# A change to a kernel

A Trainium2 kernel in raw Bass. Each change is traced through the code before it is run; then its result is given, and at the end why.

## The inputs

From the reference program:

~~~python
kernel_name = 'mk_flamingo_gated_d1_seqx_r2_9f6bb4'
~~~

The reference program's inputs, by name, type and shape:

~~~text
x: float32 [2, 2048, 512]
ctx_1024: float32 [2, 154, 512]
g_xattn: float32 [1]
g_ffn: float32 [1]
L0_xattn_wq: float32 [512, 1024]
L0_xattn_wk: float32 [512, 1024]
L0_xattn_wv: float32 [512, 1024]
L0_xattn_wo: float32 [1024, 512]
L0_xattn_bo: float32 [512]
L0_xattn_w1: float32 [512, 2048]
L0_xattn_b1: float32 [2048]
L0_xattn_w2: float32 [2048, 512]
L0_xattn_b2: float32 [512]
L0_xattn_ln1_g: float32 [512]
L0_xattn_ln1_b: float32 [512]
L0_xattn_ln2_g: float32 [512]
L0_xattn_ln2_b: float32 [512]
L0_ffn_Wg: float32 [8, 512]
L0_ffn_W1: float32 [8, 512, 2048]
L0_ffn_b1: float32 [8, 2048]
L0_ffn_W2: float32 [8, 2048, 512]
L0_ffn_b2: float32 [8, 512]
~~~

## The kernel

This version passes the check below. Parts that the changes do not touch are left out, as marked.

~~~python
from contextlib import ExitStack
import concourse.bass as bass
from concourse import mybir
F32 = mybir.dt.float32
F16 = mybir.dt.float16
I32 = mybir.dt.int32
U32 = mybir.dt.uint32
ALU = mybir.AluOpType
ACT = mybir.ActivationFunctionType
AX = mybir.AxisListType.X
P = 128
RSQRT_MAGIC = 1597463007.0
EPS = 1e-5
L2_FLOOR = 1e-24
WS = 256.0
XS = 64.0
HS = 32.0
QK_BACK = 1.0 / (WS * XS)
Y_BACK = 1.0 / (WS * HS)
RAW_RING = 4
DENSE_RING = 3
MW_RING = 4
class Chain:
    def __init__(self, eng, sem):
        self.eng, self.sem, self.n = eng, sem, 0
    def __call__(self, ins):
        self.n += 1
        ins.then_inc(self.sem, 1)
    def wait(self):
        if self.n:
            self.eng.wait_ge(self.sem, self.n)
    def reset(self):
        self.wait()
        if self.n:
            self.eng.sem_clear(self.sem)
        self.n = 0
DENSE = 8
SLOTS = 32
HALVES = 6
HALF_DENSE = 4
ITEMS = [(0, (0,)), (1, (0,)), (2, (0,)), (2, (1,)), (0, (1,)), (1, (1,))] + [(e, (0, 1)) for e in range(3, 8)]
PHASES = DENSE + len(ITEMS)
GROUPS = 8
STEPS = 8
AUX = {"A", "B", "C", "D", "E", "F", "G", "L", "pt", "k", "tt", "cp", "M"}
AUX_ACT = {"A", "B", "C", "D", "E", "G"}
START = (0, 6, 11, 16)
ROUTE = (11, 17, 22, 28)
FRONT = ("m0 m1 D0 E0 A1 N2 W0 W1 W2 W3 B1 W4 W5 W6 W7 C1 r0 r1 F0 D1 E1 A2 N3 u0 f0 Q2 B2 C2 F1 G0 D2 E2 A3 m2 f1 Q3 B3 C3 F2 G1 "
# ... lines 50 to 58 left out
        elif e[0] in "ru":
# ... lines 60 to 63 left out
def turn_tiles(i):
    return [2 * (i % 2), 2 * (i % 2) + 1] if i < HALVES else [0, 1, 2, 3]
# ... lines 66 to 73 left out
    def load(e, m, g, slot, *used):
        nonlocal ring
        order.append((e, m, ring))
        at.setdefault((g, slot), []).append(len(order) - 1)
        ring += 1
        for i in used:
            use[DENSE + i, m] = len(order) - 1
# ... lines 81 to 93 left out
def group_order(g):
    return [4, 5, 6, 7, 0, 1, 2, 3] if g == DENSE + 3 else list(range(GROUPS))
def phase_events(g):
    at = [[] for _ in range(SLOTS)]
    def put(p, *events):
        at[p] += events
    def lists(e, b, p):
        for n in range(4):
            put(p + n, ("O", e, b, n))
        put(p + 6, ("M", e, b))
# ... lines 104 to 208 left out
CONV, CONV_AT, CONV_USE = conversions()
def build(nc, t):
    x_d, ctx_d = t["x"], t["ctx_1024"]
    B, S, D = x_d.shape
    CTX = ctx_d.shape[1]
    INNER = t["L0_xattn_wq"].shape[1]
    MLP = t["L0_xattn_w1"].shape[1]
    E = t["L0_ffn_Wg"].shape[0]
    K = D // P
    CT = INNER // P
    FT = MLP // P
    HD = 64
    NT = B * S // P
    TB = S // P
    CHUNKS = NT // 4
    HALF = CHUNKS // 2
    TOPK = 256
    REST = CTX - P
# ... lines 227 to 229 left out
    z_rows = [nc.dram_tensor(f"z_scratch{b}", (S, 2 * D), F16, kind="Internal").ap() for b in range(B)]
    wp_rows = nc.dram_tensor("wp_scratch", (P, 8192), F16, kind="Internal").ap()
    W1_d, W2_d = t["L0_ffn_W1"], t["L0_ffn_W2"]
    PRO = prologue_schedule()
    PLAN = [phase_events(g) for g in range(PHASES)]
    def walk():
        for g in range(PHASES):
            for p in range(SLOTS):
                yield from PLAN[g][p]
    AUX_ORDER = [e for e in PRO if e[0] in AUX] + [e for e in walk() if e[0] in AUX]
    U = {e: n for n, e in enumerate(AUX_ORDER)}
    A = {e: n for n, e in enumerate(e for e in AUX_ORDER if e[0] in AUX_ACT)}
    PRO_BANK = {"A": ("ph", 0), "G": ("ph", 0), "F": ("ph", 1), "B": ("pa", 0), "C": ("pa", 1), "D": ("py", 2), "E": ("py", 3)}
    LISTS = [e for e in walk() if e[0] == "M"]
    LIST_AT = {e[1:]: n for n, e in enumerate(LISTS)}
# ... lines 245 to 247 left out
    def batches(g):
        return (0, 1) if g < DENSE else ITEMS[g - DENSE][1]
    def tokens(g):
        return 4 * P if len(batches(g)) == 2 else 2 * P
    def x_half(g):
        if g < DENSE:
            return g % 2, 0
        i = g - DENSE
        return (i // 2 % 2, 2 * P * (i % 2)) if i < HALVES else ((i + 1) % 2, 0)
    def y_banks(g):
        return [0, 1, 2, 3] if tokens(g) == 4 * P else turn_tiles(g - DENSE)
# ... lines 259 to 271 left out
    def staging(i):
        return (i // 2 % 2, i % 2) if i < HALVES else ((i + 1) % 2, None)
    PRE = [sum(len(turn_tiles(k)) for k in range(i)) for i in range(len(ITEMS) + 1)]
    RING_END = {}
# ... lines 276 to 280 left out
    with ExitStack() as ctx:
        def sb(name, shape, dt=F32):
            return ctx.enter_context(nc.sbuf_tensor("sb_" + name, shape, dt))
        def sem(name):
            return ctx.enter_context(nc.semaphore(name))
        WQP = sb("wq_wp0", [P, 4 * 4096], F16)
# ... lines 287 to 289 left out
        def cols(ap, at, n, k):
            return ap[:, at:at + n].rearrange("p (k n) -> p k n", k=k)
# ... lines 292 to 301 left out
        ARENA = sb("arena", [P, 4 * 2048])
# ... lines 303 to 308 left out
        QX = sb("qb_xh", [P, 3 * D])
        qb = QX[:, 0:2 * D].rearrange("p (h n) -> p h n", h=2)
        xh = QX[:, 2 * D:3 * D]
        xs = W2[:, 3 * 4096:4 * 4096].bitcast(F32).rearrange("p (j n) -> p j n", j=4)
        xn = sb("xn", [P, D])
        xT = sb("xT", [P, 2, K, P], F16)
        sq = sb("sq", [P, D])
        QREG = sb("qreg", [P, 2048])
# ... lines 317 to 319 left out
        HREG = sb("hreg", [P, 2048])
# ... lines 321 to 325 left out
        def two(c, j):
            return j % 2 if c == CHUNKS - 1 else 0
        def z_slot(c, j):
            return (z[:, 0, :], sq[:, :])[two(c, j)]
        def z_parts(c, j):
            return (z[:, 1, :], xn[:, :])[two(c, j)].bitcast(F16)
        def zT_slot(c, j):
            turned = zT[:, :, :].rearrange("p k n -> p (k n)").bitcast(F16).rearrange("p (h k n) -> p h k n", h=2, k=K)
            return (turned, xT[:, :, :, :])[two(c, j)]
        def z_turn(c, j):
            return 16 * (2 * c + j // 2 + 1)
# ... lines 337 to 346 left out
        PV = sb("wg_vals", [P, D])
# ... lines 348 to 382 left out
        trash = [PV[:, :].bitcast(mybir.dt.uint8), QX[:, 1024:1536].bitcast(mybir.dt.uint8)]
        x_parts = WP1[:, 4096:5120]
        q_parts = WP1[:, 5120:7168]
        n_parts = WP1[:, 7168:8192]
        onehot = QREG[:, :].bitcast(F16).rearrange("p (i n) -> p i n", i=TB)
        zg = xin[:, :, :].rearrange("p j n -> p (j n)").bitcast(F16).rearrange("p (j n) -> p j n", j=4)
        mraw = [WP1[:, i * 4096:(i + 1) * 4096].bitcast(F32) for i in range(2)]
        mw = [WQP[:, i * 4096:(i + 1) * 4096] for i in range(MW_RING)]
        def prob_of(b):
            return prob[:, b * TB:(b + 1) * TB, :]
        def out_tiles(i):
            a, h = staging(i)
            return [acc[a][:, n if h is None else 2 * h + n, :] for n in range(len(turn_tiles(i)))]
        py = ctx.enter_context(nc.psum_tensor("py", [P, 4, 512], F32))
        ph = ctx.enter_context(nc.psum_tensor("ph", [P, 2, 512], F32))
        pa = ctx.enter_context(nc.psum_tensor("pa", [P, 2, 512], F32))
        def bank_for(e):
            if e in PRO:
                name, q = PRO_BANK[e[0]]
                return {"ph": ph, "pa": pa, "py": py}[name][:, q, :]
            return pa[:, U[e] % 2, :]
# ... lines 404 to 432 left out
        xn_norm = sem("xn_normed")
# ... lines 434 to 438 left out
        sq_used = sem("sq_used")
        x_hi, x_lo, s_xT = sem("x_high"), sem("x_split"), sem("x_turned")
        q_hi, q_lo, s_qT = sem("q_high"), sem("q_split"), sem("q_turned")
        n_hi, n_lo, s_nT = sem("xn_high"), sem("xn_split"), sem("xn_turned")
        z_hi, z_lo = sem("z_high"), sem("z_split")
        s_zT = [sem(f"z_turned{j}") for j in range(2)]
        s_tT = [sem(f"token_turned{q}") for q in range(4)]
# ... lines 446 to 456 left out
        dve = sem("dve_chain")
# ... lines 458 to 478 left out
        def rows_of(w, k):
            return w[k * P:(k + 1) * P, :]
# ... lines 481 to 484 left out
        KV_PIECES, Q_PIECES = 2 * K, 3 * K
        def raw_view(i):
            return raw[i % RAW_RING]
# ... lines 488 to 492 left out
        def dense_view(i):
            r = draw[i % DENSE_RING]
            return r.rearrange("p (k n) -> p k n", k=K) if i % 2 == 0 else r
        def conv_up(n):
            e, m, r = CONV[n]
            if r is None:
                return [w1[i][:, :, m * 2 * P:(m + 1) * 2 * P] for i in range(2)]
            return [mw[r % MW_RING][:, i * 1024:(i + 1) * 1024].rearrange("p (k n) -> p k n", k=K) for i in range(2)]
        def conv_down(n):
            e, m, r = CONV[n]
            if r is None:
                return [w2[i][:, 2 * m:2 * m + 2, :] for i in range(2)]
            return [mw[r % MW_RING][:, 2048 + i * 1024:3072 + i * 1024].rearrange("p (f n) -> p f n", f=2) for i in range(2)]
        def raw_up(n):
            return mraw[n % 2][:, 0:1024].rearrange("p (k n) -> p k n", k=K)
        def raw_down(n):
            return mraw[n % 2][:, 1024:2048].rearrange("p (f n) -> p f n", f=2)
        def kv_list():
            out = []
            for name, *i in PRO:
                i = i[-1]
                if name == "c":
                    out += [(name, 0), (name, 1), (name, 2)]
                if name in ("K", "V"):
                    out += [(name, i, 0), (name, i, 1)]
                elif name in ("t", "m", "W"):
                    out.append((name, i))
            return out
        KV = {e: n for n, e in enumerate(kv_list())}
        def kv_at(e):
            return KV[e] % 4 if e[0] not in ("m", "W") else KV[e] % (4 if e[0] == "W" and e[1] >= 10 else 2)
# ... lines 524 to 532 left out
        KV_ACT = {e: n for n, e in enumerate(e for e in kv_list() if e[0] in ("t", "K", "W"))}
        def row0(c, j):
            return c * (4 * P) + j * P
        def b1m_of(e, f):
            return b1m[:, e * FT + f:e * FT + f + 1]
        def f_of(g, s):
            return 2 * group_order(g)[s // 2] + s % 2
        block = ctx.enter_context(nc.Block())
        @block.sync
        def _(sp):
            def load_piece(i):
                if i >= RAW_RING:
                    sp.wait_ge(raw_lo, i - RAW_RING + 1)
                sp.dma_start(raw_view(i), pieces[i][0]).then_inc(s_raw[i % RAW_RING], 16)
            def load_x(c, j):
                if c:
                    sp.wait_ge(x_used, 4 * c + j - 3)
                sp.dma_start(xin[:, j, :], x_rows[row0(c, j):row0(c, j) + P, :]).then_inc(s_x[j], 16)
            def load_dense(i):
                if i < DENSE_RING:
                    sp.wait_ge(kv_done, KV["t", i] + 1)
                else:
                    sp.wait_ge(dn_lo, i - DENSE_RING + 1)
                sp.dma_start(dense_view(i), dense[i][0]).then_inc(s_dn[i % DENSE_RING], 16)
# ... lines 557 to 605 left out
            def store_xa(c):
                for j in range(4):
                    sp.wait_ge(y_evac, EVAC[c, j])
                    sp.dma_start(out_rows[row0(c, j):row0(c, j) + P, :], acc[c % 2][:, j, :]).then_inc(s_out[c % 2][j], 16)
            def store_z(c, j):
                sp.wait_ge(z_lo, 4 * c + j + 1)
                at = row0(c % HALF, j)
                sp.dma_start(z_rows[c // HALF][at:at + P, :], z_parts(c, j)).then_inc(s_zst[j % 2], 16)
            def turn_z(c, j):
                if c == CHUNKS - 1 and j == 1:
                    sp.wait_ge(pe_aux, U["C", c, 3] + 1)
                elif c == CHUNKS - 1 and j > 1:
                    sp.wait_ge(pe_aux, U["L", c, j - 2] + 1)
                elif c or j:
                    n = 4 * c + j - 1
                    sp.wait_ge(pe_aux, U["L", n // 4, n % 4] + 1)
                sp.dma_start_transpose(out=zT_slot(c, j).rearrange("p h k n -> p (h k) n"),
                                       in_=z_parts(c, j)).then_inc(s_zT[j % 2], 16)
            def load_b2(i):
                if i >= 2:
                    sp.wait_ge(pre_done, PRE[i - 1])
                else:
                    sp.wait_ge(xh_ready, 4 * CHUNKS)
                e = ITEMS[i][0]
                sp.dma_start(mb2[i % 2], t["L0_ffn_b2"][e:e + 1, :].broadcast_to([P, D])).then_inc(s_mb2[i % 2], 16)
            def turn_x(c, j):
                n, before = 4 * (c - 1) + j, 4 * c + j - 1
                sp.wait_ge(x_lo, n + 1)
                sp.wait_ge(pe_aux, U["C", before // 4, before % 4] + 1)
                sp.dma_start_transpose(out=xT[:, :, :, :].rearrange("p h k n -> p (h k) n"), in_=x_parts).then_inc(s_xT, 16)
            def turn_q(c, j):
                n, before = 4 * (c - 1) + j, 4 * c + j - 1
                sp.wait_ge(q_lo, n + 1)
                sp.wait_ge(pe_aux, U["F", before // 4, before % 4] + 1)
                sp.dma_start_transpose(out=qT[:, :, :, :].rearrange("p h c n -> p (h c) n"), in_=q_parts).then_inc(s_qT, 16)
            def both_parts(buf):
                return ARENA[:, buf * 4096 + 2048:buf * 4096 + 4096].bitcast(F16).rearrange("p (k n) -> p k n", k=2 * K)
            def turn_xn(c, j):
                sp.wait_ge(n_lo, 4 * (c - 1) + j + 1)
                if c >= 2:
                    sp.wait_ge(h_ready, FT * (c - 1))
                sp.dma_start_transpose(out=both_parts(c % 2)[:, :, j * P:(j + 1) * P], in_=n_parts).then_inc(s_nT, 16)
            def turn_tokens(i, q):
                buf, at = x_half(DENSE + i)
                at += P * turn_tiles(i).index(q)
                sp.wait_ge(s_g[q], GATHERED[i, q])
                readers = [g for g in range(DENSE + i) if x_half(g)[0] == buf and 0 <= at - x_half(g)[1] < tokens(g)]
                sp.wait_ge(h_ready, FT * (readers[-1] + 1))
                sp.dma_start_transpose(out=both_parts(buf)[:, :, at:at + P], in_=zg[:, q, :]).then_inc(s_tT[q], 16)
# ... lines 655 to 692 left out
        def _(pool):
# ... lines 694 to 707 left out
            pool.iota(bits[:, 3:4], pattern=[[0, 1]], base=0, channel_multiplier=1,
                      allow_small_or_imprecise_dtypes=True).then_inc(s_pool0, 1)
            pool.iota(xh[:, 0:P].bitcast(I32), pattern=[[1, P]], base=P, channel_multiplier=-1,
                      allow_small_or_imprecise_dtypes=True).then_inc(s_pool0, 1)
            for i in (2, 3):
# ... lines 713 to 719 left out
            def norm_affine(c, j):
                pool.wait_ge(normed, 4 * c + j + 1)
                ch(pool.tensor_tensor(xh, xh, g1r, ALU.mult))
                ch.wait()
                pool.tensor_tensor(xh, xh, b1r, ALU.add).then_inc(xh_ready, 1)
            def add_bo(c, j):
                pool.wait_ge(q_made, 4 * c + j + 1)
                pool.tensor_tensor(qb[:, j % 2, :], qb[:, j % 2, :], bor, ALU.add).then_inc(qb_ready, 1)
            def x1_affine(c, j):
                a = acc[c % 2][:, j, :]
                pool.wait_ge(x_used, 4 * c + j + 1)
                pool.tensor_tensor(a, a, tb2r, ALU.add).then_inc(acc_ready, 1)
                pool.wait_ge(xn_norm, 4 * c + j + 1)
                ch(pool.tensor_tensor(xn[:, :], xn[:, :], g2r, ALU.mult))
                ch.wait()
                pool.tensor_tensor(xn[:, :], xn[:, :], b2r, ALU.add).then_inc(xn_ready, 1)
            def widen(b):
                pool.wait_ge(tk_prob, b + 1)
                if b:
                    pool.wait_ge(xn_ready, 4 * CHUNKS)
                else:
                    pool.wait_ge(s_wst, 16)
                for n in range(4):
                    pool.tensor_copy(rep[b][:, 512 * n:512 * n + 512].rearrange("p (t c e) -> p t c e", t=4, c=P // E),
                                     prob_of(b)[:, 4 * n:4 * n + 4, :].unsqueeze(2).broadcast_to([P, 4, P // E, E])
                                     ).then_inc(tk_wide, 1)
            def gather(i):
                e, of = ITEMS[i]
                pool.wait_ge(tk_ids, max(LIST_AT[e, b] for b in of) + 1)
                for s in range(2):
                    pool.wait_ge(s_zst[s], 32 * (HALF if of == (0,) else CHUNKS))
                for n, q in enumerate(turn_tiles(i)):
                    if i < 2:
                        pool.wait_ge(x_used, 4 * CHUNKS)
                    else:
                        before = max(k for k in range(i) if q in turn_tiles(k))
                        pool.wait_ge(s_tT[q], GATHERED[before, q])
                    at = 2 * of[0] + n
                    pool.indirect_dma_start(
                        out=zg[:, q, :], out_offset=None, in_=z_rows[at // 2][:, :],
                        in_offset=bass.IndirectOffsetOnAxis(ap=ids[:, e, at:at + 1], axis=0),
                        bounds_check=S - 1, oob_is_err=False).then_inc(s_g[q], 16)
            def scatter(i):
                e, of = ITEMS[i]
                if i == 0:
                    for j in range(4):
                        for k in range(2):
                            pool.wait_ge(s_out[k][j], 16 * HALF)
                for q in range(4):
                    if SCATTERED[i][q]:
                        pool.wait_ge(s_sc[q], 16 * SCATTERED[i][q])
                for n, (q, y) in enumerate(zip(turn_tiles(i), out_tiles(i))):
                    at = 2 * of[0] + n
                    pool.wait_ge(y_evac, EVAC[DENSE + i, y_banks(DENSE + i)[n]])
                    pool.indirect_dma_start(
                        out=out_rows[:, :], out_offset=bass.IndirectOffsetOnAxis(ap=rows_out[:, e, at:at + 1], axis=0),
                        in_=y, in_offset=None, bounds_check=B * S - 1, oob_is_err=True,
                        compute_op=ALU.add).then_inc(s_sc[q], 16)
            def gated_bias(i):
                a, h = staging(i)
                pool.wait_ge(s_mb2[i % 2], 16 * (i // 2 + 1))
                if i < 4 and h == 0:
                    for k in range(4):
                        pool.wait_ge(s_out[a][k], 16 * HALF)
                elif i >= 4:
                    for k in range(4):
                        pool.wait_ge(s_sc[k], 16 * SCATTERED[i - 1][k])
                e, of = ITEMS[i]
                pool.wait_ge(tk_ids, max(LIST_AT[e, b] for b in of) + 1)
                for n, y in enumerate(out_tiles(i)):
                    at = 2 * of[0] + n
                    pool.tensor_tensor(y, mb2[i % 2], gsb[:, e, at:at + 1].broadcast_to([P, D]), ALU.mult).then_inc(pre_done, 1)
            def event(name, *i):
                if name == "N":
                    norm_affine(*i)
                elif name == "pre":
                    gated_bias(*i)
                elif name == "Q":
                    add_bo(*i)
                elif name == ("F" if i[0] else "f"):
                    x1_affine(*i)
                elif name == "gather":
                    gather(*i)
                elif name == "px":
                    widen(*i)
            pool.wait_ge(s_crow, 2)
            norm_affine(0, 0)
            add_bo(0, 0)
            pool.wait_ge(pe_kv, KV["V", 2, 1] + 1)
            pool.memset(mT[:, :, :, :].rearrange("p b c n -> p (b c n)"), 0.0).then_inc(s_mz, 1)
            for e in PRO:
                if e[0] in ("N", "Q", "f") and e not in (("N", 0, 0), ("Q", 0, 0)):
                    event(*e)
            norm_affine(1, 0)
            add_bo(1, 0)
            for g in range(PHASES):
                for p in range(SLOTS):
                    for e in PLAN[g][p]:
                        event(*e)
                if g >= DENSE:
                    scatter(g - DENSE)
                ch.reset()
        @block.scalar
        def _(act):
            def piece_hi(i):
                act.wait_ge(s_raw[i % RAW_RING], 16 * (i // RAW_RING + 1))
                dst = pieces[i][1][0]
                act.activation(dst, raw_view(i), ACT.Copy, scale=WS).then_inc(raw_hi, 1)
            def dense_hi(i):
                act.wait_ge(s_dn[i % DENSE_RING], 16 * (i // DENSE_RING + 1))
                act.activation(dense[i][1][0], dense_view(i), ACT.Copy, scale=WS).then_inc(dn_hi, 1)
            def kv_piece(name, i):
# ... lines 832 to 836 left out
                elif name == "K":
                    for h in range(2):
                        act.wait_ge(pe_kv, KV[name, i, h] + 1)
                        if i or h:
                            act.wait_ge(kv_sq, 2 * i + h)
                        act.activation(xn[:, :], py[:, KV[name, i, h] % 4, :], ACT.Square).then_inc(act_kv, 1)
                elif name == "W":
                    act.wait_ge(pe_kv, KV[name, i] + 1)
                    act.activation(wp[i // CT][0][:, i % CT, :], py[:, kv_at((name, i)), :], ACT.Copy,
                                   scale=WS).then_inc(act_kv, 1)
            def aux_hi(e, dst, scale=1.0):
                src = bank_for(e)
                act.wait_ge(pe_aux, U[e] + 1)
                if len(dst.shape) == 3:
                    src = src.rearrange("p (k n) -> p k n", k=dst.shape[1])
                act.activation(dst, src, ACT.Copy, scale=scale).then_inc(act_aux, 1)
            def square(e, n):
                act.wait_ge(pe_aux, U[e] + 1)
                if n:
                    act.wait_ge(sq_used, n)
                act.activation(sq[:, :], bank_for(e), ACT.Square).then_inc(act_aux, 1)
            def event(e):
# ... lines 859 to 868 left out
                elif name == "a":
                    n = 4 * i[0] + i[1] - 4
                    act.wait_ge(xh_ready, n + 5)
                    act.wait_ge(s_xT if n else s_wst, 16 * max(n, 1))
                    act.activation(x_parts[:, 0:D], xh, ACT.Copy).then_inc(x_hi, 1)
                elif name == "d":
                    n = 4 * i[0] + i[1] - 4
# ... lines 876 to 878 left out
                elif name == "g":
                    n = 4 * i[0] + i[1] - 4
                    act.wait_ge(xn_ready, n + 5)
                    act.wait_ge(s_nT if n else s_wst, 16 * max(n, 1))
                    act.activation(n_parts[:, 0:D], xn[:, :], ACT.Copy).then_inc(n_hi, 1)
                elif name == "Z":
                    c, j = i
                    act.wait_ge(z_ready, 4 * c + j + 1)
                    if c == CHUNKS - 1 and j == 1:
                        act.wait_ge(n_lo, 4 * (CHUNKS - 1))
                    elif c or j:
                        n = 4 * c + j - (2 if c == CHUNKS - 1 and j > 1 else 1)
                        act.wait_ge(s_zst[n % 2], z_turn(n // 4, n % 4))
                        act.wait_ge(s_zT[n % 2], z_turn(n // 4, n % 4))
                    act.activation(z_parts(c, j)[:, 0:D], z_slot(c, j), ACT.Copy).then_inc(z_hi, 1)
                elif name == "ex":
                    act.wait_ge(tk_sub, i[0] + 1)
# ... lines 896 to 955 left out
        def _(v):
            ch = Chain(v, dve)
            TT, TS, STT = v.tensor_tensor, v.tensor_scalar, v.scalar_tensor_tensor
            def rsqrt(n, out):
                a, y, w = (nwt[:, i, 0:n] for i in range(3))
                ch.wait()
                ch(TS(y.bitcast(I32), a.bitcast(I32), -0.5, RSQRT_MAGIC, ALU.mult, ALU.add))
                for k in range(3):
                    ch.wait()
                    ch(TT(w, y, y, ALU.mult))
                    ch.wait()
                    ch(STT(w, w, -0.5, a, ALU.mult, ALU.mult))
                    ch.wait()
                    ch(STT(out if k == 2 else y, w, 1.5, y, ALU.add, ALU.mult))
                ch.wait()
            def piece_lo(i):
                v.wait_ge(raw_hi, i + 1)
                hi, lo = pieces[i][1]
                STT(lo, raw_view(i), WS, hi, ALU.mult, ALU.subtract).then_inc(raw_lo, 1)
            def dense_lo(i):
                v.wait_ge(dn_hi, i + 1)
                hi, lo = dense[i][1]
                STT(lo, dense_view(i), WS, hi, ALU.mult, ALU.subtract).then_inc(dn_lo, 1)
            def bank(src, like):
                return src.rearrange("p (k n) -> p k n", k=like.shape[1]) if len(like.shape) == 3 else src
            def aux_lo(e, hi, lo, scale=None):
                src = bank_for(e)
                v.wait_ge(act_aux, A[e] + 1)
                if scale is None:
                    TT(lo, bank(src, lo), hi, ALU.subtract).then_inc(aux_done, 1)
                else:
                    STT(lo, bank(src, lo), scale, hi, ALU.mult, ALU.subtract).then_inc(aux_done, 1)
            def sum_squares(e, h):
                v.wait_ge(act_aux, A[e] + 1)
                v.tensor_reduce(nwt[:, 0, 8 * h:8 * h + 8], sq[:, :].rearrange("p (h d) -> p h d", d=HD),
                                AX, ALU.add).then_inc(sq_used, 1)
            def normalise_heads(sums, n_sq, src, dst, scale, free):
                v.wait_ge(sums, n_sq)
                ch(TS(nwt[:, 0, :], nwt[:, 0, :], scale, L2_FLOOR * WS * XS * WS * XS * scale, ALU.mult, ALU.max))
                rsqrt(16, nwt[:, 1, :])
                for h in range(2):
                    TT(dst[h].rearrange("p (h d) -> p h d", d=HD),
                       src[h].rearrange("p (h d) -> p h d", d=HD),
                       nwt[:, 1, 8 * h:8 * h + 8].unsqueeze(2).broadcast_to([P, 8, HD]),
                       ALU.mult).then_inc(free, 1)
            def row_stats(c, j):
                if c == 1:
                    v.wait_ge(s_xs, 16)
                else:
                    v.wait_ge(s_x[j], (c + 1) * 16)
                ch(v.bn_stats(st[:, j, :], (xs if c == 1 else xin)[:, j, :]))
            def x_stats():
                ch.wait()
                for j in range(4):
                    ch(v.bn_aggr(mv[:, j, :], st[:, j, :]))
                ch.wait()
                ch(TS(nwt[:, 0, 0:4], mv[:, :, 1], EPS, None, ALU.add))
                rsqrt(4, stat[:, 1, :])
            def norm_stats():
                ch(TT(stat[:, 5, :], stat[:, 1, :], stat[:, 1, :], ALU.mult))
                ch.wait()
                ch(TT(stat[:, 5, :], stat[:, 5, :], mv[:, :, 1], ALU.mult))
                ch.wait()
                ch(TS(nwt[:, 0, 0:4], stat[:, 5, :], EPS, None, ALU.add))
                rsqrt(4, stat[:, 6, :])
                ch(STT(stat[:, 2, :], stat[:, 1, :], XS, stat[:, 6, :], ALU.mult, ALU.mult))
                ch.wait()
            def pair_stats(h):
                a, b = 2 * h, 2 * h + 2
                ch.wait()
                ch(TS(nwt[:, 0, 0:2], mv[:, a:b, 1], EPS, None, ALU.add))
                rsqrt(2, stat[:, 1, a:b])
                ch(TT(stat[:, 5, a:b], stat[:, 1, a:b], stat[:, 1, a:b], ALU.mult))
                ch.wait()
                ch(TT(stat[:, 5, a:b], stat[:, 5, a:b], mv[:, a:b, 1], ALU.mult))
                ch.wait()
                ch(TS(nwt[:, 0, 0:2], stat[:, 5, a:b], EPS, None, ALU.add))
                rsqrt(2, stat[:, 6, a:b])
                ch(STT(stat[:, 2, a:b], stat[:, 1, a:b], XS, stat[:, 6, a:b], ALU.mult, ALU.mult))
                ch.wait()
            def make_q(c, j):
                if j >= 2:
                    v.wait_ge(xn_norm, 4 * c + j - 1)
                TS(qb[:, j % 2, :], xin[:, j, :], mv[:, j, 0:1], stat[:, 1, j:j + 1], ALU.subtract,
                   ALU.mult).then_inc(q_made, 1)
            def norm_x(c, j):
                v.wait_ge(s_x[j], 16 * (c + 1))
                TS(xh, xin[:, j, :], mv[:, j, 0:1], stat[:, 2, j:j + 1], ALU.subtract,
                   ALU.mult).then_inc(normed, 1)
            def add_attention(e):
                _, c, j = e
                x1, a = qb[:, j % 2, :], acc[c % 2][:, j, :]
                v.wait_ge(pe_aux, U[e] + 1)
                v.wait_ge(qb_ready, 4 * c + j + 1)
                STT(x1, bank_for(e), QK_BACK, x1, ALU.mult, ALU.add).then_inc(aux_done, 1)
                v.wait_ge(aux_done, U[e] + 1)
                if c >= 2:
                    v.wait_ge(s_out[c % 2][j], 16 * (c // 2))
                STT(a, x1, gate[:, 2:3], xin[:, j, :], ALU.mult, ALU.add).then_inc(x_used, 1)
            def norm_attention(c, j):
                x1 = qb[:, j % 2, :]
                ch(v.bn_stats(st2[:, :], x1))
                ch.wait()
                ch(v.bn_aggr(mv2[:, :], st2[:, :]))
                ch.wait()
                a, y, w, a2 = nwt[:, 0, 0:1], nwt[:, 1, 0:1], nwt[:, 2, 0:1], nwt[:, 2, 1:2]
                ch(TS(a, mv2[:, 1:2], EPS, 1.0 / (XS * XS), ALU.add, ALU.mult))
                ch(TS(a2, mv2[:, 1:2], EPS, -0.5 / (XS * XS), ALU.add, ALU.mult))
                ch.wait()
                ch(TS(y.bitcast(I32), a.bitcast(I32), -0.5, RSQRT_MAGIC, ALU.mult, ALU.add))
                for k in range(3):
                    ch.wait()
                    ch(TS(w, y, a2, y, ALU.mult, ALU.mult))
                    ch.wait()
                    ch(TS(stat[:, 7, 0:1] if k == 2 else y, w, 1.5, y, ALU.add, ALU.mult))
                ch.wait()
                TS(xn[:, :], x1, mv2[:, 0:1], stat[:, 7, 0:1], ALU.subtract, ALU.mult).then_inc(xn_norm, 1)
            def x_part(c, j):
                n = 4 * (c - 1) + j
                v.wait_ge(x_hi, n + 1)
                TT(x_parts[:, D:2 * D], xh, x_parts[:, 0:D], ALU.subtract).then_inc(x_lo, 1)
            def q_part(c, j):
                n = 4 * (c - 1) + j
                v.wait_ge(q_hi, n + 1)
                TT(q_parts[:, INNER:2 * INNER], QREG[:, 0:INNER], q_parts[:, 0:INNER], ALU.subtract).then_inc(q_lo, 1)
            def xn_part(c, j):
                n = 4 * (c - 1) + j
                v.wait_ge(n_hi, n + 1)
                TT(n_parts[:, D:2 * D], xn[:, :], n_parts[:, 0:D], ALU.subtract).then_inc(n_lo, 1)
            def z_part(c, j):
                v.wait_ge(z_hi, 4 * c + j + 1)
                TT(z_parts(c, j)[:, D:2 * D], z_slot(c, j), z_parts(c, j)[:, 0:D], ALU.subtract).then_inc(z_lo, 1)
            def y_stats(c, j):
                v.wait_ge(y_evac, EVAC[c, j])
                ch(v.bn_stats(st[:, j, :], acc[c % 2][:, j, :]))
                ch.wait()
                ch(v.bn_aggr(mv3[:, j, :], st[:, j, :]))
            def y_deviations():
                ch.wait()
                ch(TS(nwt[:, 0, 0:4], mv3[:, :, 1], EPS, 1.0 / (XS * XS), ALU.add, ALU.mult))
                rsqrt(4, stat[:, 4, :])
            def make_z(c, j):
                if c == CHUNKS - 1 and j > 1:
                    v.wait_ge(z_lo, 4 * c + j - 1)
                elif (c or j) and not (c == CHUNKS - 1 and j == 1):
                    v.wait_ge(z_lo, 4 * c + j)
                TS(z_slot(c, j), acc[c % 2][:, j, :], mv3[:, j, 0:1], stat[:, 4, j:j + 1],
                   ALU.subtract, ALU.mult).then_inc(z_ready, 1)
            def shifted(b):
                n = U["L", HALF * b + HALF - 1, 3]
                v.wait_ge(aux_done, n + 1)
                lg = logit[:, b * TB:(b + 1) * TB, :]
                ch(v.tensor_reduce(smx[:, 0, :], lg, AX, ALU.max))
                ch.wait()
                TT(prob_of(b), lg, smx[:, 0, :].unsqueeze(2).broadcast_to([P, TB, E]),
                   ALU.subtract).then_inc(tk_sub, 1)
            def softmax(b):
                v.wait_ge(tk_exp, b + 1)
                ch(v.tensor_reduce(smx[:, 1, :], prob_of(b), AX, ALU.add))
                ch.wait()
                ch(v.reciprocal(smx[:, 0, :], smx[:, 1, :]))
                ch.wait()
                TT(prob_of(b), prob_of(b), smx[:, 0, :].unsqueeze(2).broadcast_to([P, TB, E]),
                   ALU.mult).then_inc(tk_prob, 1)
            T, cand, taken = (bits[:, i:i + 1] for i in range(3))
            def shift_of(k):
                return 4 * (STEPS - 1 - k)
            def compare(b, k):
                if k == 0:
                    v.wait_ge(aux_done, U["pt", b, 3] + 1)
                ch.wait()
                ch(TS(trash[b], rep[b], (cand if k else steps[:, 0:1]).bitcast(F32), None,
                      ALU.is_ge, ALU.add, accum_out=count[:, :]))
                ch.wait()
                TS(enough[:, 0:1], count[:, :], float(TOPK), None, ALU.is_ge).then_inc(tk_cnt, 1)
            def start_search(e):
                _, b, n = e
                v.wait_ge(pe_aux, U[e] + 1)
                if n == 0:
                    ch(v.memset(T, 0))
                v.tensor_copy(rep[b][:, 512 * n:512 * n + 512], bank_for(e)).then_inc(aux_done, 1)
            def search_step(e):
                _, b, k = e
                v.wait_ge(pe_aux, U[e] + 1)
                TS(taken, bank_for(e)[:, 0:1], -1.0, float(1 << shift_of(k)), ALU.add, ALU.mult).then_inc(aux_done, 1)
                v.wait_ge(aux_done, U[e] + 1)
                ch.wait()
                ch(TT(T, T, taken, ALU.bitwise_or))
                ch.wait()
                if k + 1 < STEPS:
                    ch(TT(cand, T, steps[:, k + 1:k + 2], ALU.bitwise_or))
            def by_tile(a):
                return a.rearrange("p (t e) -> p t e", t=TB)
            def mark(e):
# ... lines 1150 to 1152 left out
                T3 = by_tile(bank_for(e)[:, 0:P])
                TT(by_tile(masks[:, 0, :]), prob_of(b), T3, ALU.is_gt)
                TT(by_tile(masks[:, 1, :]), prob_of(b), T3, ALU.is_equal).then_inc(aux_done, 1)
                ch(v.tensor_copy(by_tile(vals[:, cs, 0]), tile_id[:, :].unsqueeze(2).broadcast_to([P, TB, E])))
                ch(TS(ps, prob_of(b).rearrange("p t e -> p (t e)"), 2.0 ** 14, None, ALU.mult))
                ch.wait()
                ch(v.tensor_copy(vals[:, cs, 1], ps))
                ch.wait()
                ch(TT(vals[:, cs, 2], ps, vals[:, cs, 1], ALU.subtract))
            def positions(e):
                b = e[1]
# ... lines 1164 to 1170 left out
                need3 = need[:, :].unsqueeze(1).broadcast_to([P, TB, E])
                ch(TT(by_tile(eqs), by_tile(pre[:, 1, :]), need3, ALU.is_lt))
                ch(TT(by_tile(pos[:, cs]), by_tile(pre[:, 1, :]), need3, ALU.min))
                ch.wait()
                ch(TT(eqs, eqs, masks[:, 1, :], ALU.mult))
                ch(TT(pos[:, cs], pos[:, cs], pre[:, 0, :], ALU.add))
                ch.wait()
                ch(TT(sel, eqs, masks[:, 0, :], ALU.add))
                ch.wait()
                ch(STT(pos[:, cs], pos[:, cs], 1.0, sel, ALU.add, ALU.mult))
# ... lines 1181 to 1183 left out
            def one_hots(e, b, n4):
                at = LIST_AT[e, b]
                if n4 == 0 and at:
                    v.wait_ge(pe_aux, U[LISTS[at - 1]] + 1)
                for n in range(4 * n4, 4 * n4 + 4):
                    c = (b * TB + n) * E + e
                    o = TS(onehot[:, n, :], iota16[:, :], pos[:, c:c + 1], None, ALU.is_equal)
                o.then_inc(tk_oh, 1)
            def lists_out(ev):
                _, e, b = ev
                v.wait_ge(pe_aux, U[ev] + 1)
                src = bank_for(ev)[:, 0:6].rearrange("p (h v) -> p h v", v=3)
                ch(v.tensor_copy(ids[:, e, 2 * b:2 * b + 2], src[:, :, 0]))
                ch(TS(rows_out[:, e, 2 * b:2 * b + 2], src[:, :, 0], float(b * S), None, ALU.add))
                v.tensor_copy(lists[:, :, :], src[:, :, 1:3]).then_inc(aux_done, 1)
                v.wait_ge(aux_done, U[ev] + 1)
                o = gs[:, e, 2 * b:2 * b + 2]
                ch(TT(o, lists[:, :, 0], lists[:, :, 1], ALU.add))
                ch.wait()
                ch(TS(o, o, 2.0 ** -14, gate[:, 5:6], ALU.mult, ALU.mult))
                ch.wait()
                TS(gsb[:, e, 2 * b:2 * b + 2], o, 1.0 / Y_BACK, None, ALU.mult).then_inc(tk_ids, 1)
            def event(e):
# ... lines 1207 to 1239 left out
                elif name == "G":
                    aux_lo(e, *(xnT[i[0] % 2][k][:, :, i[1] * P:(i[1] + 1) * P] for k in range(2)))
                elif name == "Y":
                    y_stats(*i)
                elif name == "y":
                    y_deviations()
                elif name == "Z":
                    make_z(*i)
                elif name == "L":
                    v.wait_ge(pe_aux, U[e] + 1)
                    v.tensor_reduce(logit[:, 4 * i[0] + i[1], :], bank_for(e)[:, 0:2 * E].rearrange("p (h e) -> p e h", h=2),
                                    AX, ALU.add).then_inc(aux_done, 1)
                elif name == "s1":
                    shifted(*i)
                elif name == "s2":
                    softmax(*i)
                elif name == "pt":
                    start_search(e)
                elif name == "kc":
                    compare(*i)
                elif name == "k":
                    search_step(e)
                elif name == "th":
                    v.tensor_copy(thrT, T.bitcast(F32).broadcast_to([P, P])).then_inc(tk_thr, 1)
                elif name == "tt":
                    mark(e)
                elif name == "cp":
                    positions(e)
                elif name == "O":
                    one_hots(*i)
                elif name == "M":
                    lists_out(e)
                elif name == "a":
                    x_part(*i)
                elif name == "d":
                    q_part(*i)
                elif name == "g":
                    xn_part(*i)
                elif name == "e":
                    z_part(*i)
                elif name == "v":
                    group_lo(*i)
            def split_hidden(g, s):
                n, i, N = g * FT + s, s % 2, tokens(g)
                v.wait_ge(h_high, n + 1)
                STT(hT[:, i, 1, 0:N], gf[:, i, 0:N], HS, hT[:, i, 0, 0:N], ALU.mult, ALU.subtract).then_inc(h_split, 1)
            def group_lo(n):
                v.wait_ge(mw_hi, 2 * n + 1)
                hi, lo = conv_up(n)
                STT(lo, raw_up(n), WS, hi, ALU.mult, ALU.subtract).then_inc(mw_lo, 1)
                v.wait_ge(mw_hi, 2 * n + 2)
                hi, lo = conv_down(n)
                STT(lo, raw_down(n), WS, hi, ALU.mult, ALU.subtract).then_inc(mw_lo, 1)
            def dense_out(c):
                v.wait_ge(s2_done, c * FT + FT)
                v.wait_ge(acc_ready, c * 4 + 4)
                for j in range(4):
                    STT(acc[c % 2][:, j, :], py[:, j, :], gate[:, 4:5], acc[c % 2][:, j, :],
                        ALU.mult, ALU.add).then_inc(y_evac, 1)
            def item_out(i):
                g = DENSE + i
                e, of = ITEMS[i]
                last = i == len(ITEMS) - 1
                for n, (q, y) in enumerate(zip(y_banks(g), out_tiles(i))):
                    at = 2 * of[0] + n
                    v.wait_ge(s2_done, g * FT + (FT - 1 + n if last else FT))
                    v.wait_ge(pre_done, PRE[i] + n + 1)
                    STT(y, py[:, q, :], gs[:, e, at:at + 1], y, ALU.mult, ALU.add).then_inc(y_evac, 1)
            v.wait_ge(s_ln1, 32)
            TS(b1r, b1r, XS, None, ALU.mult).then_inc(s_crow, 1)
            v.wait_ge(s_ctx, 64)
            for i in range(3):
# ... lines 1312 to 1318 left out
            for i in range(3):
                TS(ctx_t[i], ctx_t[i], mv[:, i, 0:1], stat[:, 0, i:i + 1], ALU.subtract, ALU.mult).then_inc(ctx_norm, 1)
            def constants():
                v.wait_ge(s_tanh, 1)
# ... lines 1323 to 1334 left out
                ch.wait()
                STT(wgT[:, :, E:2 * E], src, WS, wgT[:, :, 0:E], ALU.mult, ALU.subtract).then_inc(kv_done, 1)
                mod = xh[:, 0:P].bitcast(I32)
                v.wait_ge(s_pool0, 5)
                ch(TS(mod, mod, E - 1, None, ALU.bitwise_and))
# ... lines 1340 to 1348 left out
            def kv_piece(name, i):
                def bank_of(*e):
                    return py[:, kv_at(e), :]
                if name == "t":
                    v.wait_ge(act_kv, KV_ACT[name, i] + 1)
                    hi, lo = (knT[:, h, :, i * P:(i + 1) * P] for h in range(2))
                    TT(lo, bank_of("t", i).rearrange("p (k n) -> p k n", k=K), hi,
                       ALU.subtract).then_inc(kv_done, 1)
                elif name == "K":
                    for h in range(2):
                        v.wait_ge(act_kv, KV_ACT[name, i, h] + 1)
                        v.tensor_reduce(nwt[:, 0, 8 * h:8 * h + 8], xn[:, :].rearrange("p (h d) -> p h d", d=HD),
                                        AX, ALU.add).then_inc(kv_sq, 1)
                    normalise_heads(kv_sq, 2 * i + 2, [bank_of("K", i, h) for h in range(2)],
# ... lines 1363 to 1382 left out
                elif name == "W":
                    v.wait_ge(act_kv, KV_ACT[name, i] + 1)
                    hi, lo = (wp[i // CT][h][:, i % CT, :] for h in range(2))
                    STT(lo, bank_of("W", i), WS, hi, ALU.mult, ALU.subtract).then_inc(kv_done, 1)
            for e in PRO:
                if e[0] == "P":
# ... lines 1389 to 1428 left out
        def _(pe):
            mm, tr = pe.matmul, pe.transpose
            PASSES = ((0, 0), (0, 1), (1, 0))
            def free_bank(e):
                if U[e] >= 2:
                    pe.wait_ge(aux_done, U[e] - 1)
            def transposes(src, out):
                for k in range(K):
                    n = tr(out[:, k * P:(k + 1) * P], src[:, k * P:(k + 1) * P], ident[:, :])
                n.then_inc(pe_aux, 1)
            def split_product(out, lhs, rhs, n):
                for k in range(n):
                    for i, (a, b) in enumerate(PASSES):
                        x = mm(out, lhs(a, k), rhs(b, k), start=(k == 0 and i == 0), stop=(k == n - 1 and i == 2))
                return x
# ... lines 1444 to 1475 left out
            def last_down(g):
                banks, early, late = y_banks(g), FT - 2, FT - 1
                for f, j in ((early, 0), (early, 1), (early, 2), (late, 0), (late, 1), (late, 2), (early, 3), (late, 3)):
                    if j == 0:
                        pe.wait_ge(h_split, g * FT + f + 1)
                    w = conv_down(CONV_USE[g, group_order(g)[f // 2]])
                    for i, (a, b) in enumerate(PASSES):
                        x = mm(py[:, banks[j], :], hT[:, f % 2, a, j * P:(j + 1) * P], w[b][:, f % 2, :],
                               start=False, stop=(f == late and i == 2))
                    if f == late:
                        x.then_inc(s2_done, 1)
            def event(e):
# ... lines 1488 to 1495 left out
                if name == "A":
                    pe.wait_ge(xh_ready, 4 * i[0] + i[1] + 1)
                    transposes(xh, out)
                elif name in ("B", "C"):
                    h = int(name == "C")
# ... lines 1501 to 1517 left out
                elif name == "G":
                    pe.wait_ge(xn_ready, 4 * i[0] + i[1] + 1)
                    transposes(xn, out)
                elif name == "L":
                    c, j = i
# ... lines 1523 to 1545 left out
            def ranks(out, mk):
                mt = mk.rearrange("p g (t e) -> p g t e", t=TB)
                for n in range(TB):
                    mm(out[:, 256:256 + E], ones16[:, :], mt[:, 0, n, :], start=(n == 0), stop=(n == TB - 1))
                mm(out[:, 0:256], below16[:, :], mk.rearrange("p g c -> p (g c)"), start=True, stop=False,
                   skip_group_check=True)
                pre4 = out[:, 0:256].rearrange("p (g t e) -> p g t e", g=2, t=TB)
                for n in range(TB - 1):
                    x = mm(pre4[:, :, n + 1:TB, :], ones16[:, :],
                           mt[:, :, n:n + 1, :].broadcast_to([P, 2, TB - 1 - n, E]),
                           start=False, stop=(n == TB - 2), skip_group_check=True)
                x.then_inc(pe_aux, 1)
            def one_list(ev, out):
                _, e, b = ev
                pe.wait_ge(tk_oh, 4 * LIST_AT[e, b] + 4)
                for h in range(2):
                    for n in range(TB):
                        x = mm(out[:, 3 * h:3 * h + 3], onehot[:, n, h * P:(h + 1) * P],
                               vals[:, (b * TB + n) * E + e, :], start=(n == 0), stop=(n == TB - 1))
                x.then_inc(pe_aux, 1)
            pe.wait_ge(s_pool0, 3)
            def after_user(e):
                if e in KV:
                    pe.wait_ge(kv_done, KV[e] + 1)
                elif e:
                    pe.wait_ge(aux_done, U[e] + 1)
            def kv_bank(*e):
                after_user(BEFORE[e])
                return py[:, kv_at(e), :]
# ... lines 1575 to 1645 left out
_INS = ["x", "ctx_1024", "g_xattn", "g_ffn", "L0_xattn_wq", "L0_xattn_wk", "L0_xattn_wv", "L0_xattn_wo",
# ... lines 1647 to 1649 left out
def kernel(**inputs):
# ... lines 1651 to 1656 left out
    for name in _INS:
        a = _np.ascontiguousarray(inputs[name])
        arrays[f"in_{name}_dram"] = a
        tensors[name] = nc.dram_tensor(f"in_{name}_dram", a.shape, _mybir.dt.from_np(a.dtype),
                                       kind="ExternalInput").ap()
    tensors["out"] = nc.dram_tensor("out_0_dram", (2, 2048, 512), _mybir.dt.float32, kind="ExternalOutput").ap()
# ... lines 1663 to 1666 left out
~~~

## The check

Each version is built for the chip and then run in the instruction-level simulator with its race detector on. The run must end, and the outputs must be finite and agree with the reference within bounds. A version can fail by a data race, a semaphore race, a deadlock, NaN or inf, wrong values, a read of memory that it has not written, or a refusal by the build. The simulator fills memory that was never written with NaN and refuses most reads of bytes that still belong to an earlier tile.

## Change 1, to the kernel above

~~~diff
--- before.py
+++ after.py
@@ -775,6 +775,17 @@
                         out=out_rows[:, :], out_offset=bass.IndirectOffsetOnAxis(ap=rows_out[:, e, at:at + 1], axis=0),
                         in_=y, in_offset=None, bounds_check=B * S - 1, oob_is_err=True,
                         compute_op=ALU.add).then_inc(s_sc[q], 16)
+            def x_part(c, j):
+                n = 4 * (c - 1) + j
+                pool.wait_ge(x_hi, n + 1)
+                pool.tensor_tensor(x_parts[:, D:2 * D], xh, x_parts[:, 0:D], ALU.subtract).then_inc(x_lo, 1)
+            def xn_part(c, j):
+                n = 4 * (c - 1) + j
+                pool.wait_ge(n_hi, n + 1)
+                pool.tensor_tensor(n_parts[:, D:2 * D], xn[:, :], n_parts[:, 0:D], ALU.subtract).then_inc(n_lo, 1)
+            def z_part(c, j):
+                pool.wait_ge(z_hi, 4 * c + j + 1)
+                pool.tensor_tensor(z_parts(c, j)[:, D:2 * D], z_slot(c, j), z_parts(c, j)[:, 0:D], ALU.subtract).then_inc(z_lo, 1)
             def gated_bias(i):
                 a, h = staging(i)
                 pool.wait_ge(s_mb2[i % 2], 16 * (i // 2 + 1))
@@ -794,6 +805,12 @@
                     norm_affine(*i)
                 elif name == "pre":
                     gated_bias(*i)
+                elif name == "a":
+                    x_part(*i)
+                elif name == "g":
+                    xn_part(*i)
+                elif name == "e":
+                    z_part(*i)
                 elif name == "Q":
                     add_bo(*i)
                 elif name == ("F" if i[0] else "f"):
@@ -1040,6 +1057,8 @@
                    ALU.mult).then_inc(q_made, 1)
             def norm_x(c, j):
                 v.wait_ge(s_x[j], 16 * (c + 1))
+                if 4 * c + j > 4:
+                    v.wait_ge(x_lo, 4 * c + j - 4)
                 TS(xh, xin[:, j, :], mv[:, j, 0:1], stat[:, 2, j:j + 1], ALU.subtract,
                    ALU.mult).then_inc(normed, 1)
             def add_attention(e):
@@ -1069,22 +1088,13 @@
                     ch.wait()
                     ch(TS(stat[:, 7, 0:1] if k == 2 else y, w, 1.5, y, ALU.add, ALU.mult))
                 ch.wait()
+                if 4 * c + j > 4:
+                    v.wait_ge(n_lo, 4 * c + j - 4)
                 TS(xn[:, :], x1, mv2[:, 0:1], stat[:, 7, 0:1], ALU.subtract, ALU.mult).then_inc(xn_norm, 1)
-            def x_part(c, j):
-                n = 4 * (c - 1) + j
-                v.wait_ge(x_hi, n + 1)
-                TT(x_parts[:, D:2 * D], xh, x_parts[:, 0:D], ALU.subtract).then_inc(x_lo, 1)
             def q_part(c, j):
                 n = 4 * (c - 1) + j
                 v.wait_ge(q_hi, n + 1)
                 TT(q_parts[:, INNER:2 * INNER], QREG[:, 0:INNER], q_parts[:, 0:INNER], ALU.subtract).then_inc(q_lo, 1)
-            def xn_part(c, j):
-                n = 4 * (c - 1) + j
-                v.wait_ge(n_hi, n + 1)
-                TT(n_parts[:, D:2 * D], xn[:, :], n_parts[:, 0:D], ALU.subtract).then_inc(n_lo, 1)
-            def z_part(c, j):
-                v.wait_ge(z_hi, 4 * c + j + 1)
-                TT(z_parts(c, j)[:, D:2 * D], z_slot(c, j), z_parts(c, j)[:, 0:D], ALU.subtract).then_inc(z_lo, 1)
             def y_stats(c, j):
                 v.wait_ge(y_evac, EVAC[c, j])
                 ch(v.bn_stats(st[:, j, :], acc[c % 2][:, j, :]))
@@ -1269,14 +1279,8 @@
                     one_hots(*i)
                 elif name == "M":
                     lists_out(e)
-                elif name == "a":
-                    x_part(*i)
                 elif name == "d":
                     q_part(*i)
-                elif name == "g":
-                    xn_part(*i)
-                elif name == "e":
-                    z_part(*i)
                 elif name == "v":
                     group_lo(*i)
             def split_hidden(g, s):
~~~

### Trace

1. Hunks in order.
- Pool gains `x_part` (reads `xh`, `x_parts[:, 0:D]`, writes `x_parts[:, D:2 * D]`, counts `x_lo`), `xn_part` (`xn`, `n_parts`, `n_lo`) and `z_part` (`z_slot`, `z_parts`, `z_lo`).
- Pool `event` dispatches "a", "g" and "e" to them.
- `norm_x` gains a wait on `x_lo >= 4c+j-4` when `4 * c + j > 4`.
- `norm_attention` gains the same form on `n_lo`, and the three vector bodies go, with their waits on `x_hi`, `n_hi` and `z_hi`.
- The three vector dispatches go.

2. Legality. `xh`, `xn`, `x_parts`, `n_parts`, `z_slot` and `z_parts` are all views of `sb(...)` tensors or slices beside them, so no PSUM operand reaches Pool. The Trainium skill's "GPSIMD Engine Reference" bars that engine from PSUM, and gives `tensor_tensor` as an ordinary operation there. Inputs are fp32 and fp16, output fp16, each width `D` = 512. The moved bodies use `pool.tensor_tensor`, `ALU.subtract` and outer names only. `x_hi`, `n_hi` and `z_hi` keep their single incrementer on the scalar engine. No space is added.

3. Is `xh` overwritten while Pool still reads it? With B=2, S=2048: NT=32, CHUNKS=8. Let m = 4c+j.
- `x_part` for m uses n=m-4 and raises `x_lo` to m-3.
- `norm_x` for m=5 waits `x_lo >= 1`, the part of m=4. For m=18 it waits 14, the part of m=17. For m=31 it waits 27, the part of m=30.
- m=4 has no wait; its predecessor m=3 belongs to chunk 0, for which n would be negative, so no split existed there.
- The scalar read of `xh` finished before `x_hi`, which Pool awaited.

The new line orders the write of `xh` for m after Pool's read for m-1.

4. Does Pool read settled `xh`? The writer is `pool.tensor_tensor(xh, xh, b1r, ALU.add).then_inc(xh_ready, 1)`. The scalar "a" waits `xh_ready >= n + 5` = m+1, copies, raises `x_hi`; Pool waits `x_hi >= n+1`. The skill's "GPSIMD Engine Reference" warns that consecutive Pool instructions are no barrier between cores; here the semaphore chain through the scalar engine supplies completion. In the other direction, the next `norm_affine` writes `xh` only after `normed`, which follows the `x_lo` wait.

5. Same test for `xn`. `norm_attention` m=5 waits `n_lo >= 1`; m=31 waits 27, the part of m=30. Pool's own rewrite in `x1_affine` waits `xn_norm >= m+1`, hence follows. The read in `xn_part` follows `n_hi`, after `xn_ready >= m+1`. After the last chunk `xn` becomes `z_parts(7, 1)`: scalar "Z" for c=7, j=1 waits `n_lo >= 4 * (CHUNKS - 1)` = 28, the full count from n=27. Pool's last read of `xn` is therefore finished before that write.

6. `z_slot` and `z_parts` need no new wait if the old ones count semaphores rather than lean on the queue.
- `make_z` m=1 waits `z_lo >= 1`; m=17 waits 17; m=28 waits 28: all previous parts.
- m=29 uses `sq` and has no earlier z reader there.
- m=30 waits `4 * c + j - 1` = 29, so part 28 is over, same slot; m=31 waits 30, so part 29 is over.
- The scalar overwrite of `z_parts` waits `s_zst` and `s_zT`, whose DMAs waited on `z_lo` directly (`store_z`) or read data made before. `turn_z` itself has no `z_lo` wait, but on the same sync queue it is issued after `store_z` only if the calls stand so; those call lines are left out. Its ordering with the lo half still comes from a `z_lo` wait by that sequencer, whichever engine increments.

7. Destination halves. `x_parts[:, D:2 * D]` for the next m is written after `x_hi`, which waited `s_xT >= 16 n`, the previous transpose complete. `n_parts` is covered by `s_nT` likewise. First trip n=0: the scalar engine waits `s_wst >= 16`, so the store of `WP1` has finished reading.

8. Later reuse by the vector engine. `trash[1]` is `QX[:, 1024:1536]`, which is `xh` (2D:3D). The vector `compare(1, k)` writes it without an `x_lo` wait. Can the Pool read of m=31 be alive? That part feeds `turn_x`, then q, attention, `add_attention(7,3)`, MLP, logits and `widen(1)`, which waits `xn_ready >= 32`; `compare` waits `aux_done` of ("pt", 1, 3), derived from it. The read is long finished. For `sq` and `z`, vector work after ("L", 7, 3) waits a matmul fed by the transposed z parts. The `mraw[1]` overlay of `x_parts` and `n_parts` is loaded in `load_group`, whose lines are left out.

9. Can Pool now sit in a cycle? All engines walk the same `PLAN`.
- In the old vector code `x_part(m-1)` and `norm_x(m)` stood on one queue, so the former had to stand earlier on that queue. If "N" is also the vector's `norm_x` event, Pool meets "a"(m-1) before "N"(m), and the wait on `x_lo` is reachable.
- For "F"(m) Pool waits `xn_norm`, which now needs "g"(m-1). The same reasoning places "g"(m-1) ahead if the vector runs `norm_attention` under "F". Those dispatch lines are left out.
- Pool blocks in "a" on `x_hi`; the scalar "a" itself waits `xh_ready` from earlier Pool work and the prior transpose, or `s_wst` for n=0.

10. Pool's prologue filter accepts only "N", "Q", "f". Would an "a", "g" or "e" in `PRO` be dropped? "a" and "g" index n = 4*(c-1)+j, so begin at chunk 1; "e" needs `y_stats`, after chunk 0's MLP. The shown part of `FRONT` has none. `phase_events` and `prologue_schedule` are partly left out.

11. Tail of Pool's phase loop: `scatter(g - DENSE)` blocks on `y_evac` of that item. An "e"(7, j) placed in the phase after could hold `make_z` on `z_lo` while Pool waits for `item_out`. That bites only if `item_out` stands behind such a `make_z` on the vector queue; its call position is left out. Z work of chunk 7 becomes ready after `dense_out(7)`, before item 0 is due, which speaks for phase 8 and no cycle. `ch.reset` is unaffected: the moved instructions are not in Pool's chain.

12. Weighing. No fault appears in printed lines. The riskiest new access is Pool's read of `xh` against the vector's next `norm_x`; it is closed by `v.wait_ge(x_lo, 4 * c + j - 4)`, with the `n_lo` twin for `xn` and existing `z_lo` waits for z. What remains is a deadlock through Pool's event order, resting on unseen placement. The forecast is a pass.

Verdict before the run: it passes the check (chance of passing: 77 in 100).

### Result

The version passed the check. It also gave the right result on a Trainium2 chip.

## Why change 1 passed

A near version failed with a data race:

~~~text
RaceCondition: Single-core race (core 0)
WRITE(sb_xn) without proper synchronization with prior op READ(sb_xn) which is Pool instruction #63, but this WRITE is only synchronized with Pool instructions through #61.
Prior Instruction I-1122 :  PL TensorTensor wait:S[xn_high]>=1 out=[dt.float16@sb_wp1_set+7680:[[8192, 128], [1, 512]]] in=[dt.float32@sb_xn_set:[[512, 128], [1, 512]], dt.float16@sb_wp1_set+7168:[[8192, 128], [1, 512]]] op=AluOpType.subtract  update:S[xn_split]++1
[cut]
~~~

From that version to this one:

~~~diff
--- before.py
+++ after.py
@@ -1058,4 +1058,6 @@
             def norm_x(c, j):
                 v.wait_ge(s_x[j], 16 * (c + 1))
+                if 4 * c + j > 4:
+                    v.wait_ge(x_lo, 4 * c + j - 4)
                 TS(xh, xin[:, j, :], mv[:, j, 0:1], stat[:, 2, j:j + 1], ALU.subtract,
                    ALU.mult).then_inc(normed, 1)
@@ -1087,4 +1089,6 @@
                     ch(TS(stat[:, 7, 0:1] if k == 2 else y, w, 1.5, y, ALU.add, ALU.mult))
                 ch.wait()
+                if 4 * c + j > 4:
+                    v.wait_ge(n_lo, 4 * c + j - 4)
                 TS(xn[:, :], x1, mv2[:, 0:1], stat[:, 7, 0:1], ALU.subtract, ALU.mult).then_inc(xn_norm, 1)
             def q_part(c, j):
~~~

The split of `xn` now runs on Pool, while the next write of `xn` stays on the vector engine in `norm_attention`. Before the change both stood on the vector queue. The weakest place is that overwrite. It is kept right by `v.wait_ge(n_lo, 4 * c + j - 4)`: the write for m=5 waits 1, the count Pool raises after splitting m=4, and the write for m=31 waits 27, raised by the split of m=30.

The near version lacked this line and its `x_lo` twin in `norm_x`. Its message names I-1122, a Pool subtract reading `sb_xn` after `S[xn_high]>=1` and updating `xn_split`. That is `xn_part` with n=0, m=4. The conflicting write is likely `norm_attention` for m=5; it was ordered only through Pool instruction #61, while the read was #63. Hunk 2 adds the missing edge. Hunk 1 adds the like wait on `x_lo` before the write of `xh`; a run lacking hunk 1 alone is not run.

The deciding rule comes from the code and the message: a read moved to another engine must be ordered before the buffer's next writer, here for `xn` by a semaphore wait. The z path already had such waits on `z_lo` in `make_z`.

The trace in hindsight. The forecast was right. Step 5 decided it: the recounted waits match the last split before each overwrite, for m=5 and 31 on `xn`; those of step 3 match too, for m=5, 18 and 31 on `xh`. Step 6's `z_lo` values 1, 17, 28, 29 and 30 also hold.

Step 12 ranked `xh` first and `xn` as its twin; the near run reported `xn`.

Step 6 on the `turn_z` order, step 8 on `load_group`, step 9 on the vector dispatch, step 10 on the schedules and step 11 on the place of `item_out` rested on left-out lines. The pass settles their doubts for the simulator: no deadlock, no dropped event, no race on those reuses. The chip run gave the right result.

To carry over. When a read is moved from one engine's queue to another, find each later writer of that buffer that stayed behind, and check that it waits on the moved reader's completion count, or on something derived from it, recounted for the first and last trips.
